# A change to a kernel

A Trainium2 kernel in raw Bass. Each change is traced through the code before it is run; then its result is given, and at the end why.

## The inputs

From the reference program:

~~~python
kernel_name = 'mk_pixart_seq_d1_seqx_r2_87c654'
~~~

The reference program's inputs, by name, type and shape:

~~~text
x: float32 [16, 224, 512]
cond_1024: float32 [16, 512]
ctx_1024: float32 [16, 750, 512]
L0_xcond_W_mod: float32 [512, 3072]
L0_xcond_b_mod: float32 [3072]
L0_xcond_W_qkv: float32 [512, 1536]
L0_xcond_b_qkv: float32 [1536]
L0_xcond_W_proj: float32 [512, 512]
L0_xcond_b_proj: float32 [512]
L0_xcond_W_qc: float32 [512, 512]
L0_xcond_b_qc: float32 [512]
L0_xcond_W_kvc: float32 [512, 1024]
L0_xcond_b_kvc: float32 [1024]
L0_xcond_W_cproj: float32 [512, 512]
L0_xcond_b_cproj: float32 [512]
L0_xcond_W_mlp1: float32 [512, 2048]
L0_xcond_b_mlp1: float32 [2048]
L0_xcond_W_mlp2: float32 [2048, 512]
L0_xcond_b_mlp2: float32 [512]
~~~

## The kernel

This version passes the check below. Parts that the changes do not touch are left out, as marked.

~~~python
from contextlib import ExitStack
import concourse.bass as bass
from concourse import mybir
ALU = mybir.AluOpType
ACT = mybir.ActivationFunctionType
F32 = mybir.dt.float32
F32R = mybir.dt.float32r
AX_X = mybir.AxisListType.X
P = 128
B, N, H = 16, 224, 512
S = 750
NH, HD = 16, 32
# ... lines 13 to 16 left out
ST, SN = 6, S // 6
# ... lines 18 to 22 left out
class Batch:
    def __init__(self, c, i=0):
        self.c, self.i = c, i
        self.par = c % 2
    def plus(self, d):
        return Batch(self.c + d, self.i)
    def index(self):
        return self.i * 2 + self.c
    def n(self, per, k):
        return self.i * (2 * per) + (self.c * per + k)
    def pair(self, per, k=0):
        return self.i * per + ((self.c // 2) * per + k)
# ... lines 35 to 75 left out
def condition_phase(nc, cond_t, w_mod, b_mod, gates, mod_t, ident):
    NM = 6 * H
    with ExitStack() as ctx:
        sb, ps, sem = alloc(nc, ctx, "condition")
        c_in = sb("c_in", [P, KC, B])
# ... lines 81 to 94 left out
        ORDER = [SHIFT_A, SCALE_A, SHIFT_M, SCALE_M, GATE_A, GATE_M]
        block = ctx.enter_context(nc.Block())
        @block.sync
        def _(sp):
            sp.dma_start(c_in[:], cond_t).then_inc(cond_in, 16)
# ... lines 100 to 107 left out
        def _(act):
            act.wait_ge(cond_in, 16)
            act.activation(c_exp[:], c_in[:], ACT.Exp, scale=-1.0).then_inc(exp_done, 1)
        @block.vector
        def _(dve):
# ... lines 113 to 117 left out
            dve.tensor_tensor(c_silu[:], c_in[:], c_inv[:], ALU.mult).then_inc(silu_done, 1)
            dve.wait_ge(bm_in, 16)
            for n, m in enumerate(ORDER):
                dve.wait_ge(acc_done, n + 1)
                at = slice(m * H, (m + 1) * H)
                one = 1.0 if m in (SCALE_A, SCALE_M) else 0.0
                dve.scalar_tensor_tensor(out=rows[:, at], in0=acc[m][0:B, :], scalar=one, in1=bm[:, at],
# ... lines 125 to 129 left out
        def _(pe):
# ... lines 131 to 137 left out
            for n, m in enumerate((SHIFT_A, SCALE_A, SHIFT_M, SCALE_M)):
                for k in range(KC):
                    at = (n * KC + k) * B
                    last = pe.transpose(cols[:, at:at + B], rows[:, m * H + k * P:m * H + (k + 1) * P], ident[0:B, 0:B])
            last.then_inc(cols_done, 1)
def split_weights(nc, phase, parts):
    RING = 4
    with ExitStack() as ctx:
# ... lines 146 to 157 left out
        def _(sp):
            for t, item in enumerate(items):
                src, _, _, st, _ = views(item, t % RING)
                wait(sp, low_done, t - RING + 1)
                sp.dma_start(st, src).then_inc(w_in[t % RING], 16)
        @block.scalar
        def _(act):
            for t, item in enumerate(items):
                _, hi, _, st, f = views(item, t % RING)
                act.wait_ge(w_in[t % RING], 16 * (t // RING + 1))
                act.activation(hi, st, ACT.Identity, scale=f).then_inc(high_done, 1)
        @block.vector
        def _(dve):
            for t, item in enumerate(items):
                _, hi, lo, st, f = views(item, t % RING)
                dve.wait_ge(high_done, t + 1)
                dve.scalar_tensor_tensor(out=lo, in0=st, scalar=f, in1=hi.bitcast(F32), op0=ALU.mult,
# ... lines 175 to 185 left out
def self_phase(nc, x, w_qkv, b_qkv_t, w_proj, b_proj, w_qc, b_qc_t, gates, x1, qc, mod_t, ident, select, neg_half, eps):
    with ExitStack() as ctx:
# ... lines 188 to 257 left out
        def _(sp):
# ... lines 259 to 280 left out
            def body(b, att, nxt, prv):
                a, z = b.plus(1), b.plus(-1)
                if prv:
                    load_res(z)
                if nxt and not (isinstance(b.i, int) and b.c == B - 2):
                    load_x(b.plus(2))
# ... lines 287 to 302 left out
        def _(pe):
            def trans_x(b):
                pe.wait_ge(xhat1, b.n(1, 1))
                for c in range(2):
                    for k in range(2):
                        for t in range(QT):
                            at = k * N + t * QN
                            last = pe.transpose(pj_ps[c][:, at:at + QN], x_in[:, t, (2 * c + k) * P:(2 * c + k + 1) * P], ident[0:QN, 0:QN])
                    last.then_inc(xT_ps, 1)
            def channels(c, w, first_chunk, src, done):
                for m in range(2):
                    at = (first_chunk + m) * P
                    for k in range(KC):
                        last = product(pe, pj_ps[c][:, m * N:(m + 1) * N], (w[0][:, k, at:at + P], w[1][:, k, at:at + P]),
                                       (src[0][:, k], src[1][:, k]), k == 0, k == KC - 1)
                last.then_inc(done, 1)
            def tokens(c, t, w, at, src, done):
                for k in range(KC):
                    last = product(pe, pj_ps[c][0:QN, :], tuple(s[:, k, t * QN:(t + 1) * QN] for s in src),
                                   (w[0][:, k, at:at + H], w[1][:, k, at:at + H]), k == 0, k == KC - 1)
# ... lines 323 to 333 left out
            def trans_p(b, h):
                pe.wait_ge(exped, b.n(NH, h + 1))
                wait(pe, pT_done, b.n(NH, h - 1))
                for kt in range(QT):
                    for t in range(QT):
                        at = kt * N + t * QN
                        last = pe.transpose(tr_ps[h % 2][0:QN, at:at + QN], pr[:, h % 2, t, kt * QN:(kt + 1) * QN], ident[0:QN, 0:QN])
# ... lines 341 to 360 left out
            def trans_y(b):
                pe.wait_ge(xhat2, b.n(1, 1))
                for c in range(2):
                    for k in range(2):
                        for t in range(QT):
                            at = k * N + t * QN
                            last = pe.transpose(pj_ps[c][:, at:at + QN], x_res[:, t, (2 * c + k) * P:(2 * c + k + 1) * P], ident[0:QN, 0:QN])
                    last.then_inc(yT_ps, 1)
            def body(b, att, nxt, prv):
                a, z = b.plus(1), b.plus(-1)
# ... lines 371 to 434 left out
        def _(dve):
            def stats(b, src, ready, value, st, mv, s_stats, s_mv):
                for t in range(QT):
                    dve.wait_ge(ready, value(t))
                    last = dve.bn_stats(st[:, t], src[:, t])
                last.then_inc(s_stats, 1)
                dve.wait_ge(s_stats, b.n(1, 1))
                dve.memset(turn[:], 0.0)
                for t in range(QT):
                    last = dve.bn_aggr(mv[:, t], st[:, t])
                last.then_inc(s_mv, 1)
            def neg_mean(b, mv, rs, nm, s_rstd, s_nmr):
                dve.wait_ge(s_rstd, b.n(1, 1))
                dve.scalar_tensor_tensor(out=nm[:], in0=mv[:, :, 0], scalar=-1.0, in1=rs[:], op0=ALU.mult, op1=ALU.mult).then_inc(s_nmr, 1)
# ... lines 449 to 457 left out
            def lows(b, c, high, low, bias, first_chunk):
                dve.wait_ge(high, b.n(2, c + 1))
                for m in range(2):
                    last = dve.scalar_tensor_tensor(out=nat[1][:, 2 * c + m], in0=pj_ps[c][:, m * N:(m + 1) * N],
                                                    scalar=bias[:, first_chunk + m:first_chunk + m + 1],
                                                    in1=nat[0][:, 2 * c + m].bitcast(F32), op0=ALU.add, op1=ALU.subtract)
                last.then_inc(low, 1)
# ... lines 465 to 498 left out
            def body(b, att, nxt, prv):
                a, z = b.plus(1), b.plus(-1)
                for h in range(NH):
# ... lines 502 to 514 left out
                    if nxt and h == 0:
                        stats(a, x_in, x_loaded, lambda t: a.n(16, 16), st1, mv1, stats1, mvs1)
                    if nxt and h == 1:
                        neg_mean(a, mv1, rs1, nm1, rstd1, nmr1)
# ... lines 519 to 528 left out
                    if prv and h == 9:
                        stats(z, y, summed, lambda t: z.n(2, t + 1), st2, mv2, stats2, mvs2)
                    if prv and h == 10:
                        neg_mean(z, mv2, rs2, nm2, rstd2, nmr2)
# ... lines 533 to 540 left out
            stats(a, x_in, x_loaded, lambda t: 16, st1, mv1, stats1, mvs1)
            neg_mean(a, mv1, rs1, nm1, rstd1, nmr1)
# ... lines 543 to 549 left out
        def _(act):
            def apply_ln(b, src, dst, rs, nm, s_nmr, s_out):
                act.wait_ge(s_nmr, b.n(1, 1))
                for t in range(QT):
                    last = act.activation(dst[:, t], src[:, t], ACT.Identity, bias=nm[:, t:t + 1], scale=rs[:, t:t + 1])
                last.then_inc(s_out, 1)
# ... lines 556 to 559 left out
            def highs(b, c, ready, high, bias, first_chunk):
                act.wait_ge(ready, b.n(2, c + 1))
                for m in range(2):
                    last = act.activation(nat[0][:, 2 * c + m], pj_ps[c][:, m * N:(m + 1) * N], ACT.Identity,
                                          bias=bias[:, first_chunk + m:first_chunk + m + 1])
                last.then_inc(high, 1)
# ... lines 566 to 569 left out
            def exps(b, h):
# ... lines 571 to 574 left out
                for t in range(QT):
                    last = act.activation(pr[:, h % 2, t], sc_ps[h % 2][0:QN, t * N:(t + 1) * N], ACT.Exp,
                                          bias=nmax[:, h % 2, t:t + 1], accum_out=rsum[:, (h // HPG) % 2, h % HPG, t:t + 1])
# ... lines 578 to 586 left out
            def highs_o(b):
                wait(act, c_ps, b.n(2, 0))
                for g in range(KC):
                    act.wait_ge(o_done, b.n(KC, g + 1))
                    act.activation(yT[0][:, g], ou[:, g], ACT.Identity, bias=bqkv[:, 2 * KC + g:2 * KC + g + 1]).then_inc(oT_h, 1)
# ... lines 592 to 596 left out
            def body(b, att, nxt, prv):
                a, z = b.plus(1), b.plus(-1)
                for h in range(NH):
# ... lines 600 to 609 left out
                    if nxt and h == 1:
                        apply_ln(a, x_in, x_in, rs1, nm1, nmr1, xhat1)
# ... lines 612 to 624 left out
                    if prv and h == 10:
                        apply_ln(z, y, x_res, rs2, nm2, nmr2, xhat2)
# ... lines 627 to 639 left out
            apply_ln(a, x_in, x_in, rs1, nm1, nmr1, xhat1)
# ... lines 641 to 650 left out
        def _(pool):
            def rstd(b, mv, ve, rs, s_mv, s_ve, s_rstd):
# ... lines 653 to 655 left out
                pool.tensor_tensor(rs[:], ve[:], neg_half[0:QN, 0:QT], ALU.pow).then_inc(s_rstd, 1)
# ... lines 657 to 667 left out
            def body(b, att, nxt, prv):
                a, z = b.plus(1), b.plus(-1)
# ... lines 670 to 680 left out
def cross_phase(nc, ctx_in_dram, w_kvc, b_kvc_t, qc, o_dram, ident, select, neg_half, eps):
    with ExitStack() as ctx:
# ... lines 683 to 691 left out
        vt = sb("vt", [SN, 2, ST, H])
        c_in = sb("c_in", [SN, ST, H])
        pr = sb("pr", [QN, 2, QT, S])
        prT = sb("prT", [SN, HPG, ST, N])
# ... lines 696 to 701 left out
        st = sb("st", [SN, ST, 6])
        turn = sb("turn", [1, 1])
        mv = sb("mv", [SN, ST, 2])
        ve, rs, nm = sb("ve", [SN, ST]), sb("rs", [SN, ST]), sb("nm", [SN, ST])
# ... lines 706 to 711 left out
        c_loaded, stats_done, mvs, vareps, rstd, nmr, chat = (sem(s) for s in ("c_loaded", "stats_done", "mvs", "vareps", "rstd", "nmr", "chat"))
# ... lines 713 to 715 left out
        k_stacked = [sem(f"k_stacked{g}") for g in range(KC)]
        q_stacked = [sem(f"q_stacked{g}") for g in range(KC)]
        scored_t = [sem(f"scored_t{t}") for t in range(QT)]
        maxed, exped, pT_ps = sem("maxed"), sem("exped"), sem("pT_ps")
        pT_dve, pT_act = sem("pT_dve"), sem("pT_act")
        pv_done, inverted, rT_ps, rT_done, rb_ps, rb_done, o_done = (sem(s) for s in ("pv_done", "inverted", "rT_ps", "rT_done", "rb_ps", "rb_done", "o_done"))
        o_out = [sem(f"o_out{i}") for i in range(2)]
        STACK, QSTACK = 16 * HPG * TERMS, 16 * TERMS
        HALVES = ((0, SHALF[0]), (SHALF[0], SHALF[1]))
        FILL = [[("c", 0), ("c", 1)], [("c", 2), ("c", 3)], [("c", 4), ("c", 5)], [("v", 0)],
                [("k", 0, 0)], [("k", 0, 1)], [("v", 1)], [("k", 1, 0)], [("k", 1, 1)], [("k", 2, 0)],
                [("k", 2, 1), ("v", 2)], [("v", 3)], [("k", 3, 0)], [("k", 3, 1)], [("v", 4)], [("v", 5)]]
        ORDER = [f for step in FILL for f in step]
        block = ctx.enter_context(nc.Block())
        def bodies(eng, body):
            body(Batch(0), True, True, False)
            body(Batch(1), True, True, True)
            with eng.Fori(0, (B - 4) // 2) as i:
                body(Batch(2, i), True, True, True)
                body(Batch(3, i), True, True, True)
            body(Batch(B - 2), True, True, True)
            body(Batch(B - 1), True, False, True)
            body(Batch(B), False, False, True)
        def bank_free(eng, b, fill):
            at = ORDER.index(fill)
            if at == 0:
                wait(eng, v_done, b.n(ST, 0))
                return
            kind, *where = ORDER[at - 1]
            if kind == "c":
                eng.wait_ge(cT_l, b.n(ST, where[0] + 1))
            elif kind == "k":
                eng.wait_ge(k_l, b.n(2 * KC, 2 * where[0] + where[1] + 1))
            else:
                eng.wait_ge(v_done, b.n(ST, where[0] + 1))
        def far(b):
            return not (isinstance(b.i, int) and b.c > B - 3)
        @block.sync
        def _(sp):
            def load_c(b):
                wait(sp, cT_ps, b.n(ST, 0))
                sp.dma_start(c_in[:], ctx_in_dram[bass.ds(b.index(), 1)].rearrange("a (t p) n -> p (a t) n", p=SN)).then_inc(c_loaded, 16)
            def load_q(b, g):
                wait(sp, scored_t[QT - 1], b.n(NH, HPG * (g + 1) - NH))
                for r, s in enumerate((0, 0, 1)):
                    src = qc[bass.ds(b.index(), 1), s, g * P:(g + 1) * P].rearrange("a (j d) t -> d (a j) t", d=HD)
                    sp.dma_start(qst[HD * r:HD * r + HD, g].bitcast(F32), src).then_inc(q_stacked[g], 16)
            def stack_k(b, g):
                sp.wait_ge(k_l, b.n(2 * KC, 2 * g + 2))
                wait(sp, scored_t[QT - 1], b.n(NH, HPG * (g + 1) - NH))
                for j in range(HPG):
                    for r, s in enumerate((0, 1, 0)):
                        sp.dma_start(kst[HD * r:HD * r + HD, g, j].bitcast(F32),
                                     nat[s][HD * j:HD * j + HD, g % 2].bitcast(F32)).then_inc(k_stacked[g], 16)
            def body(b, att, nxt, prv):
                a = b.plus(1)
                if far(b):
                    load_c(b.plus(2))
                for g in range(KC):
                    if nxt:
                        load_q(a, g)
                        stack_k(a, g)
            load_c(Batch(0))
            load_c(Batch(1))
            for g in range(KC):
                load_q(Batch(0), g)
            for g in range(KC):
                stack_k(Batch(0), g)
            bodies(sp, body)
        @block.tensor
        def _(pe):
            def fill_(b, fill):
                bank_free(pe, b, fill)
# ... lines 789 to 795 stand in the diff
                elif kind == "k":
                    g, half = where
                    pe.wait_ge(cT_l, b.n(ST, ST))
                    c0, cn = HALVES[half]
                    for k in range(KC):
                        last = product(pe, pj_ps[:, 0:cn], tuple(w[:, k, g * P:(g + 1) * P] for w in wkv),
                                       tuple(c[:, k, c0:c0 + cn] for c in cT), k == 0, k == KC - 1)
                    last.then_inc(k_ps, 1)
                else:
                    t, = where
                    pe.wait_ge(cT_l, b.n(ST, ST))
                    for k in range(KC):
                        last = product(pe, pj_ps[0:SN, :], tuple(c[:, k, t * SN:(t + 1) * SN] for c in cT),
                                       tuple(w[:, k, H:2 * H] for w in wkv), k == 0, k == KC - 1)
                    last.then_inc(v_ps, 1)
            def score(b, h):
                g, j = h // HPG, h % HPG
                if j == 0:
                    pe.wait_ge(k_stacked[g], b.n(STACK, STACK))
                    pe.wait_ge(q_stacked[g], b.n(QSTACK, QSTACK))
                for t in range(QT):
                    wait(pe, exped, b.n(NH * QT, h * QT + t - 1))
                    for c0, cn in HALVES:
                        last = pe.matmul(sc_ps[t][0:QN, SC0 + c0:SC0 + c0 + cn], qst[:, g, j, t * QN:(t + 1) * QN],
                                         kst[:, g, j, c0:c0 + cn], start=True, stop=True)
                    last.then_inc(scored_t[t], 1)
            def trans_p(b, h, c):
                if c == 0:
                    pe.wait_ge(exped, b.n(NH * QT, (h + 1) * QT))
                    wait(pe, pT_act, b.n(2 * NH, 2 * h - 1))
                if c == 1:
                    wait(pe, pT_act, b.n(2 * NH, 2 * h))
                if c == 2:
                    pe.wait_ge(pT_dve, b.n(NH, h + 1))
                for m in range(2):
                    for t in range(QT):
                        at = m * N + t * QN
                        kt = 2 * c + m
                        last = pe.transpose(tr_ps[(3 * h + c) % 2][0:SN, at:at + QN], pr[:, h % 2, t, kt * SN:(kt + 1) * SN], ident[0:QN, 0:QN])
                last.then_inc(pT_ps, 1)
            def pv(b, g):
                pe.wait_ge(pT_dve, b.n(NH, HPG * (g + 1)))
                pe.wait_ge(pT_act, b.n(2 * NH, 2 * HPG * (g + 1)))
                if g == 0:
                    pe.wait_ge(v_done, b.n(ST, ST))
                wait(pe, o_done, b.n(KC, g))
                for kt in range(ST):
                    for j in range(HPG):
                        ch = g * P + j * HD
                        last = pe.matmul(or_ps[HD * j:HD * j + HD, 0:N], vt[:, b.par, kt, ch:ch + HD], prT[:, j, kt],
                                         start=kt == 0, stop=kt == ST - 1)
                last.then_inc(pv_done, 1)
                pe.wait_ge(inverted, b.n(KC, g + 1))
                for t in range(QT):
                    last = pe.transpose(or_ps[0:HPG, R0 + t * QN:R0 + (t + 1) * QN], rinv[:, :, t], ident[0:QN, 0:QN])
                last.then_inc(rT_ps, 1)
            def spread(b, g):
                pe.wait_ge(rT_done, b.n(KC, g + 1))
                pe.matmul(or_ps[:, R0:R0 + N], select[:], rT[:], start=True, stop=True).then_inc(rb_ps, 1)
            def body(b, att, nxt, prv):
                a, z = b.plus(1), b.plus(-1)
                for h in range(NH):
                    if h == 1 and prv:
                        pv(z, KC - 1)
                    if h % HPG == 1 and h > 1 and att:
                        pv(b, h // HPG - 1)
                    for c in range(ST // 2):
                        if c == 2 and nxt:
                            fill_(a, FILL[h][0])
                        if h > 0 and att:
# ... lines 866 to 871 stand in the diff
                        spread(b, h // HPG - 1)
                    if h < NH - 1 and att:
# ... lines 874 to 895 stand in the diff
                last.then_inc(mvs, 1)
            def neg_mean(b, half):
                dve.wait_ge(rstd, b.n(2, half + 1))
                at = slice(3 * half, 3 * half + 3)
                dve.scalar_tensor_tensor(out=nm[:, at], in0=mv[:, at, 0], scalar=-1.0, in1=rs[:, at], op0=ALU.mult, op1=ALU.mult).then_inc(nmr, 1)
            def low(b, fill):
                kind, *where = fill
                if kind == "c":
                    t, = where
                    dve.wait_ge(cT_h, b.n(ST, t + 1))
                    at = slice(t * SN, (t + 1) * SN)
                    dve.tensor_tensor(cT[1][:, :, at], pj_ps[:, 0:KC * SN].rearrange("p (k n) -> p k n", k=KC),
                                      cT[0][:, :, at].bitcast(F32), ALU.subtract).then_inc(cT_l, 1)
                if kind == "k":
                    g, half = where
                    c0, cn = HALVES[half]
                    dve.wait_ge(k_h, b.n(2 * KC, 2 * g + half + 1))
                    dve.scalar_tensor_tensor(out=nat[1][:, g % 2, c0:c0 + cn], in0=pj_ps[:, 0:cn], scalar=bkv[:, g:g + 1],
                                             in1=nat[0][:, g % 2, c0:c0 + cn].bitcast(F32), op0=ALU.add, op1=ALU.subtract).then_inc(k_l, 1)
                if kind == "v":
                    t, = where
                    dve.wait_ge(v_ps, b.n(ST, t + 1))
                    wait(dve, pv_done, b.n(KC, -KC))
                    dve.tensor_copy(vt[:, b.par, t], pj_ps[0:SN, :]).then_inc(v_done, 1)
            def row_max(b, h, t):
                dve.wait_ge(scored_t[t], b.n(NH, h + 1))
                wait(dve, exped, b.n(NH * QT, (h - 2) * QT + t + 1))
                dve.tensor_reduce(nmax[:, h % 2, t:t + 1], sc_ps[t][0:QN, SC0:SC0 + S], AX_X, ALU.max, negate=True).then_inc(maxed, 1)
            def copy_p(b, h):
                dve.wait_ge(pT_ps, b.n(3 * NH, 3 * h + 1))
                if h % HPG == 0:
                    wait(dve, pv_done, b.n(KC, h // HPG))
                dve.tensor_copy(prT[:, h % HPG, 0:2], tr_ps[3 * h % 2][0:SN, 0:2 * N].rearrange("p (k t) -> p k t", k=2)).then_inc(pT_dve, 1)
            def invert(b, g):
                dve.wait_ge(exped, b.n(NH * QT, HPG * QT * (g + 1)))
                wait(dve, rT_ps, b.n(KC, g))
                dve.reciprocal(rinv[:], rsum[:, g % 2]).then_inc(inverted, 1)
            def normalize(b, g):
                dve.wait_ge(rb_done, b.n(KC, g + 1))
                wait(dve, o_out[g % 2], b.n(32, 16 * (g // 2)))
                dve.tensor_tensor(ou[:, g % 2], or_ps[:, 0:N], rb[:], ALU.mult).then_inc(o_done, 1)
            def body(b, att, nxt, prv):
                a, z = b.plus(1), b.plus(-1)
                for h in range(NH):
                    if h == 0 and prv:
                        invert(z, KC - 1)
                    if h % HPG == 0 and h > 0 and att:
                        invert(b, h // HPG - 1)
                    if h > 0 and att:
                        copy_p(b, h - 1)
                    if h == 0 and prv:
# ... lines 947 to 985 stand in the diff
                    t, = where
                    act.wait_ge(cT_ps, b.n(ST, t + 1))
                    if t == 0:
                        wait(act, v_ps, b.n(ST, 0))
                        wait(act, k_ps, b.n(2 * KC, 0))
                    act.copy(cT[0][:, :, t * SN:(t + 1) * SN], pj_ps[:, 0:KC * SN].rearrange("p (k n) -> p k n", k=KC)).then_inc(cT_h, 1)
                elif kind == "k":
                    g, half = where
                    c0, cn = HALVES[half]
                    act.wait_ge(k_ps, b.n(2 * KC, 2 * g + half + 1))
                    if half == 0:
                        if g >= 2:
                            act.wait_ge(k_stacked[g - 2], b.n(STACK, STACK))
                        else:
                            wait(act, k_stacked[g + 2], b.n(STACK, 0))
                    act.activation(nat[0][:, g % 2, c0:c0 + cn], pj_ps[:, 0:cn], ACT.Identity, bias=bkv[:, g:g + 1]).then_inc(k_h, 1)
            def exps(b, h):
                wait(act, pT_ps, b.n(3 * NH, 3 * (h - 1)))
                if h % HPG == 0:
                    wait(act, inverted, b.n(KC, h // HPG - 1))
                for t in range(QT):
                    act.wait_ge(maxed, b.n(NH * QT, h * QT + t + 1))
                    act.activation(pr[:, h % 2, t], sc_ps[t][0:QN, SC0:SC0 + S], ACT.Exp, bias=nmax[:, h % 2, t:t + 1],
                                   accum_out=rsum[:, (h // HPG) % 2, h % HPG, t:t + 1]).then_inc(exped, 1)
            def copy_p(b, h, c):
                act.wait_ge(pT_ps, b.n(3 * NH, 3 * h + c + 1))
                if h % HPG == 0 and c == 1:
                    wait(act, pv_done, b.n(KC, h // HPG))
                act.copy(prT[:, h % HPG, 2 * c:2 * c + 2], tr_ps[(3 * h + c) % 2][0:SN, 0:2 * N].rearrange("p (k t) -> p k t", k=2)).then_inc(pT_act, 1)
            def copy_rT(b, g):
                act.wait_ge(rT_ps, b.n(KC, g + 1))
                wait(act, rb_ps, b.n(KC, g))
                act.copy(rT[:], or_ps[0:HPG, R0:R0 + N]).then_inc(rT_done, 1)
            def copy_rb(b, g):
                act.wait_ge(rb_ps, b.n(KC, g + 1))
                wait(act, o_done, b.n(KC, g))
                act.copy(rb[:], or_ps[:, R0:R0 + N]).then_inc(rb_done, 1)
            def body(b, att, nxt, prv):
                a, z = b.plus(1), b.plus(-1)
                for h in range(NH):
                    for c in (1, 2):
                        if c == 2 and nxt:
                            high(a, FILL[h][0])
                        if h > 0 and att:
                            copy_p(b, h - 1, c)
                        if h == 0 and prv:
                            copy_p(z, NH - 1, c)
                    if h == 1 and prv:
                        copy_rT(z, KC - 1)
                    if h % HPG == 1 and h > 1 and att:
                        copy_rT(b, h // HPG - 1)
                    if h == 2 and prv:
# ... lines 1038 to 1057 stand in the diff
        def _(pool):
            def inverse_std(b, half):
                at = slice(3 * half, 3 * half + 3)
                pool.wait_ge(mvs, b.n(2, half + 1))
                pool.tensor_tensor(ve[:, at], mv[:, at, 1], eps[0:SN, 0:3], ALU.add).then_inc(vareps, 1)
                pool.wait_ge(vareps, b.n(2, half + 1))
                pool.tensor_tensor(rs[:, at], ve[:, at], neg_half[0:SN, 0:3], ALU.pow).then_inc(rstd, 1)
            def store(b, g):
                pool.wait_ge(o_done, b.n(KC, g + 1))
                pool.dma_start(o_dram[bass.ds(b.index(), 1), g * P:(g + 1) * P].rearrange("a p t -> p (a t)"), ou[:, g % 2]).then_inc(o_out[g % 2], 16)
            def body(b, att, nxt, prv):
# ... lines 1069 to 1083 stand in the diff
                    inverse_std(b, half)
            bodies(pool, body)
            for i in range(2):
                pool.wait_ge(o_out[i], 32 * B)
def mlp_phase(nc, x1, o_dram, b_vc_t, w_cproj, b_cproj, w_mlp1, b_mlp1_t, w_mlp2, b_mlp2, gates, out, mod_t, ident, neg_half, eps):
    MC = MLP // P
    PAIRS = MC // 2
    GR = 3
    with ExitStack() as ctx:
        sb, ps, sem = alloc(nc, ctx, "mlp")
        wcp = [sb(f"wcp_{s}", [P, KC, H], F32R) for s in "hl"]
        w1 = [sb(f"w1_{s}", [P, KC, MLP], F32R) for s in "hl"]
        w2 = [sb(f"w2_{s}", [P, MC, H], F32R) for s in "hl"]
        bv = sb("bv", [P, KC])
        b1 = sb("b1", [P, MC])
        bcp, b2 = sb("bcp", [QN, H]), sb("b2", [QN, H])
        rows = lambda v: v.rearrange("(a n) -> a n", a=1).broadcast_to([QN, H])
        load_columns(nc, "mlp", [(bv[:], b_vc_t), (b1[:], b_mlp1_t), (bcp[:], rows(b_cproj)), (b2[:], rows(b_mlp2))])
        split_weights(nc, "mlp", [(w_cproj, wcp[0], wcp[1], 1.0), (w_mlp1, w1[0], w1[1], 1.0), (w_mlp2, w2[0], w2[1], 1.0)])
        o_in = sb("o_in", [P, KC, N])
        oT = [sb(f"oT_{s}", [P, KC, N], F32R) for s in "hl"]
        x_in = sb("x_in", [QN, QT, H])
        x2 = sb("x2", [QN, 2, QT, H])
        y = sb("y", [QN, QT, H])
        gate = sb("gate", [QN, H])
        xv = sb("xv", [P, KC, N])
        xT = [sb(f"xT_{s}", [P, KC, N], F32R) for s in "hl"]
        hv = sb("hv", [P, 2, 2, N])
        hT = [sb(f"hT_{s}", [P, GR, 2, N], F32R) for s in "hl"]
        turn = sb("turn", [1, 1])
        st, mv = sb("st", [QN, QT, 6]), sb("mv", [QN, QT, 2])
        ve, rs, nm = sb("ve", [QN, QT]), sb("rs", [QN, QT]), sb("nm", [QN, QT])
        h_ps = [ps(f"h_ps{i}") for i in range(2)]
        a_ps = [ps(f"a_ps{i}") for i in range(2)]
        c_ps = [ps(f"c_ps{i}") for i in range(2)]
        t_ps = [ps(f"t_ps{i}") for i in range(2)]
        o_loaded, x_loaded, gate_loaded = sem("o_loaded"), sem("x_loaded"), sem("gate_loaded")
        oT_h, oT_l, cp_ps, cp_done, x2_done = (sem(s) for s in ("oT_h", "oT_l", "cp_ps", "cp_done", "x2_done"))
        stats_done, mvs, vareps, rstd, nmr, xhat = (sem(s) for s in ("stats_done", "mvs", "vareps", "rstd", "nmr", "xhat"))
        xT_ps, xT_v, xT_h, xT_l = sem("xT_ps"), sem("xT_v"), sem("xT_h"), sem("xT_l")
        h_mm, h_act, h_h, h_l, h_used = (sem(s) for s in ("h_mm", "h_act", "h_h", "h_l", "h_used"))
        y_done, gated, summed, out_done = (sem(s) for s in ("y_done", "gated", "summed", "out_done"))
        block = ctx.enter_context(nc.Block())
        def bodies(eng, body):
            body(Batch(0), True, True, False)
            body(Batch(1), True, True, True)
            with eng.Fori(0, (B - 4) // 2) as i:
                body(Batch(2, i), True, True, True)
                body(Batch(3, i), True, True, True)
            body(Batch(B - 2), True, True, True)
            body(Batch(B - 1), True, False, True)
            body(Batch(B), False, False, True)
        @block.sync
        def _(sp):
            def load(b):
                wait(sp, oT_l, b.n(KC, 0))
                sp.dma_start(o_in[:], o_dram[bass.ds(b.index(), 1)].rearrange("a (g p) t -> p (a g) t", p=P)).then_inc(o_loaded, 16)
                wait(sp, xT_ps, b.n(2, 0))
                sp.dma_start(x_in[:], x1[bass.ds(b.index(), 1)].rearrange("a (t p) n -> p (a t) n", p=QN)).then_inc(x_loaded, 16)
            def finish(b):
                wait(sp, gated, b.n(2, 0))
                sp.dma_start(gate[:], gates[1, bass.ds(b.index(), 1)].broadcast_to([QN, H])).then_inc(gate_loaded, 16)
                for t in range(QT):
                    sp.wait_ge(summed, b.n(2, t + 1))
                    sp.dma_start(out[bass.ds(b.index(), 1), t * QN:(t + 1) * QN].rearrange("a p n -> p (a n)"), y[:, t]).then_inc(out_done, 16)
            def body(b, att, nxt, prv):
                if prv:
                    finish(b.plus(-1))
                if nxt and not (isinstance(b.i, int) and b.c == B - 2):
                    load(b.plus(2))
            load(Batch(0))
            load(Batch(1))
# ... lines 1156 to 1158 left out
        def _(pe):
# ... lines 1160 to 1166 left out
            def trans_x(b):
                pe.wait_ge(xhat, b.n(1, 1))
                wait(pe, xT_v, b.n(1, 0))
                for c in range(2):
                    for k in range(2):
                        for t in range(QT):
                            at = k * N + t * QN
                            last = pe.transpose(t_ps[c][:, at:at + QN], x_in[:, t, (2 * c + k) * P:(2 * c + k + 1) * P], ident[0:QN, 0:QN])
                    last.then_inc(xT_ps, 1)
            def hidden(b, p):
# ... lines 1177 to 1179 left out
                for m in range(2):
                    at = (2 * p + m) * P
                    for k in range(KC):
                        last = product(pe, h_ps[p % 2][:, m * N:(m + 1) * N], tuple(w[:, k, at:at + P] for w in w1),
# ... lines 1184 to 1194 left out
            def body(b, att, nxt, prv):
                a = b.plus(1)
# ... lines 1197 to 1213 left out
        def _(dve):
# ... lines 1215 to 1223 left out
            def stats(b):
                for t in range(QT):
                    dve.wait_ge(x2_done, b.n(2, t + 1))
                    last = dve.bn_stats(st[:, t], x2[:, b.par, t])
                last.then_inc(stats_done, 1)
                dve.wait_ge(stats_done, b.n(1, 1))
                dve.memset(turn[:], 0.0)
                for t in range(QT):
                    last = dve.bn_aggr(mv[:, t], st[:, t])
                last.then_inc(mvs, 1)
            def neg_mean(b):
                dve.wait_ge(rstd, b.n(1, 1))
                dve.scalar_tensor_tensor(out=nm[:], in0=mv[:, :, 0], scalar=-1.0, in1=rs[:], op0=ALU.mult, op1=ALU.mult).then_inc(nmr, 1)
# ... lines 1237 to 1255 left out
            def body(b, att, nxt, prv):
                a, z = b.plus(1), b.plus(-1)
# ... lines 1258 to 1260 left out
                for p in range(PAIRS):
# ... lines 1262 to 1267 left out
                    if nxt and p == 4:
                        stats(a)
                    if nxt and p == 5:
                        neg_mean(a)
# ... lines 1272 to 1277 left out
            stats(a)
            neg_mean(a)
# ... lines 1280 to 1282 left out
        def _(act):
            def high_o(b):
                act.wait_ge(o_loaded, b.n(16, 16))
                wait(act, cp_ps, b.n(2, 0))
                for g in range(KC):
                    act.activation(oT[0][:, g], o_in[:, g], ACT.Identity, bias=bv[:, g:g + 1]).then_inc(oT_h, 1)
            def apply_ln(b):
                act.wait_ge(nmr, b.n(1, 1))
                for t in range(QT):
                    last = act.activation(x_in[:, t], x2[:, b.par, t], ACT.Identity, bias=nm[:, t:t + 1], scale=rs[:, t:t + 1])
                last.then_inc(xhat, 1)
# ... lines 1294 to 1297 left out
            def gelu(b, p):
                act.wait_ge(h_mm, b.n(PAIRS, p + 1))
                wait(act, h_l, b.n(PAIRS, p - 1))
                for m in range(2):
                    c = 2 * p + m
                    last = act.activation(hv[:, p % 2, m], h_ps[p % 2][:, m * N:(m + 1) * N], ACT.Gelu_apprx_tanh, bias=b1[:, c:c + 1])
                last.then_inc(h_act, 1)
            def body(b, att, nxt, prv):
                a = b.plus(1)
                for p in range(PAIRS):
# ... lines 1308 to 1311 left out
                    if nxt and p == 5:
                        apply_ln(a)
# ... lines 1314 to 1317 left out
            apply_ln(a)
# ... lines 1319 to 1321 left out
        def _(pool):
# ... lines 1323 to 1327 left out
            def inverse_std(b):
                pool.wait_ge(mvs, b.n(1, 1))
                pool.tensor_tensor(ve[:], mv[:, :, 1], eps[0:QN, 0:QT], ALU.add).then_inc(vareps, 1)
                pool.wait_ge(vareps, b.n(1, 1))
                pool.tensor_tensor(rs[:], ve[:], neg_half[0:QN, 0:QT], ALU.pow).then_inc(rstd, 1)
# ... lines 1333 to 1342 left out
            def front(b):
                for t in range(QT):
                    add_x1(b, t)
                inverse_std(b)
                low_x(b)
            def body(b, att, nxt, prv):
                if prv:
                    for t in range(QT):
                        gated_sum(b.plus(-1), t)
                if nxt:
                    front(b.plus(1))
# ... lines 1354 to 1394 left out
~~~

## The check

Each version is built for the chip and then run in the instruction-level simulator with its race detector on. The run must end, and the outputs must be finite and agree with the reference within bounds. A version can fail by a data race, a semaphore race, a deadlock, NaN or inf, wrong values, a read of memory that it has not written, or a refusal by the build. The simulator fills memory that was never written with NaN and refuses most reads of bytes that still belong to an earlier tile.

## Change 1, to the kernel above

~~~diff
--- before.py
+++ after.py
@@ -789,7 +789,7 @@
                 kind, *where = fill
                 if kind == "c":
                     t, = where
-                    pe.wait_ge(chat, b.n(2, t // 3 + 1))
+                    pe.wait_ge(chat, b.n(ST, t + 1))
                     for k in range(KC):
                         last = pe.transpose(pj_ps[:, k * SN:(k + 1) * SN], c_in[:, t, k * P:(k + 1) * P], ident[0:SN, 0:SN])
                     last.then_inc(cT_ps, 1)
@@ -866,6 +866,8 @@
                             trans_p(b, h - 1, c)
                         if h == 0 and prv:
                             trans_p(z, NH - 1, c)
+                    if nxt and len(FILL[h]) > 1:
+                        fill_(a, FILL[h][1])
                     if h == 2 and prv:
                         spread(z, KC - 1)
                     if h % HPG == 2 and h > 2 and att:
@@ -874,22 +876,19 @@
                         score(b, h + 1)
                     if h == NH - 1 and nxt:
                         score(a, 0)
-                    if nxt and len(FILL[h]) > 1:
-                        fill_(a, FILL[h][1])
             for f in ORDER:
                 fill_(Batch(0), f)
             score(Batch(0), 0)
             bodies(pe, body)
         @block.vector
         def _(dve):
-            def stats(b, half):
-                if half == 0:
+            def stats(b, t):
+                if t == 0:
                     dve.wait_ge(c_loaded, b.n(16, 16))
+                dve.bn_stats(st[:, t], c_in[:, t]).then_inc(stats_done, 1)
+            def aggregate(b, half):
                 at = range(3 * half, 3 * half + 3)
-                for t in at:
-                    last = dve.bn_stats(st[:, t], c_in[:, t])
-                last.then_inc(stats_done, 1)
-                dve.wait_ge(stats_done, b.n(2, half + 1))
+                dve.wait_ge(stats_done, b.n(ST, 3 * half + 3))
                 dve.memset(turn[:], 0.0)
                 for t in at:
                     last = dve.bn_aggr(mv[:, t], st[:, t])
@@ -947,39 +946,42 @@
                         copy_p(z, NH - 1)
                     if nxt:
                         low(a, FILL[h][0])
+                    if nxt and len(FILL[h]) > 1:
+                        low(a, FILL[h][1])
                     for t in range(QT):
                         if h < NH - 1 and att:
                             row_max(b, h + 1, t)
                         if h == NH - 1 and nxt:
                             row_max(a, 0, t)
-                    if nxt and len(FILL[h]) > 1:
-                        low(a, FILL[h][1])
                     if h == 3 and prv:
                         normalize(z, KC - 1)
                     if h % HPG == 3 and h > 3 and att:
                         normalize(b, h // HPG - 1)
-                    if far(b) and h in (8, 11):
-                        stats(b.plus(2), 0 if h == 8 else 1)
-                    if far(b) and h in (9, 12):
-                        neg_mean(b.plus(2), 0 if h == 9 else 1)
-            for half in range(2):
-                stats(Batch(0), half)
-                neg_mean(Batch(0), half)
+                    if far(b) and 3 <= h < 3 + ST:
+                        stats(b.plus(2), h - 3)
+                    if far(b) and h in (6, 9):
+                        aggregate(b.plus(2), h // 3 - 2)
+                    if far(b) and h in (7, 10):
+                        neg_mean(b.plus(2), h // 3 - 2)
+            def norm(b):
+                for t in range(ST):
+                    stats(b, t)
+                for half in range(2):
+                    aggregate(b, half)
+                    neg_mean(b, half)
+            norm(Batch(0))
             for f in ORDER:
                 low(Batch(0), f)
-            for half in range(2):
-                stats(Batch(1), half)
-                neg_mean(Batch(1), half)
+            norm(Batch(1))
             for t in range(QT):
                 row_max(Batch(0), 0, t)
             bodies(dve, body)
         @block.scalar
         def _(act):
-            def apply_ln(b, half):
-                act.wait_ge(nmr, b.n(2, half + 1))
-                for t in range(3 * half, 3 * half + 3):
-                    last = act.activation(c_in[:, t], c_in[:, t], ACT.Identity, bias=nm[:, t:t + 1], scale=rs[:, t:t + 1])
-                last.then_inc(chat, 1)
+            def apply_ln(b, t):
+                if t % 3 == 0:
+                    act.wait_ge(nmr, b.n(2, t // 3 + 1))
+                act.activation(c_in[:, t], c_in[:, t], ACT.Identity, bias=nm[:, t:t + 1], scale=rs[:, t:t + 1]).then_inc(chat, 1)
             def high(b, fill):
                 kind, *where = fill
                 if kind == "c":
@@ -1038,20 +1040,20 @@
                         copy_rb(z, KC - 1)
                     if h % HPG == 2 and h > 2 and att:
                         copy_rb(b, h // HPG - 1)
+                    if nxt and len(FILL[h]) > 1:
+                        high(a, FILL[h][1])
                     if h < NH - 1 and att:
                         exps(b, h + 1)
                     if h == NH - 1 and nxt:
                         exps(a, 0)
-                    if nxt and len(FILL[h]) > 1:
-                        high(a, FILL[h][1])
-                    if far(b) and h in (10, 13):
-                        apply_ln(b.plus(2), 0 if h == 10 else 1)
-            for half in range(2):
-                apply_ln(Batch(0), half)
+                    if far(b) and 8 <= h < 8 + ST:
+                        apply_ln(b.plus(2), h - 8)
+            for t in range(ST):
+                apply_ln(Batch(0), t)
             for f in ORDER:
                 high(Batch(0), f)
-            for half in range(2):
-                apply_ln(Batch(1), half)
+            for t in range(ST):
+                apply_ln(Batch(1), t)
             exps(Batch(0), 0)
             bodies(act, body)
         @block.gpsimd
@@ -1069,15 +1071,14 @@
                 z = b.plus(-1)
                 if prv:
                     store(z, KC - 1)
+                if far(b):
+                    inverse_std(b.plus(2), 0)
                 if att:
                     store(b, 0)
                 if far(b):
-                    inverse_std(b.plus(2), 0)
+                    inverse_std(b.plus(2), 1)
                 if att:
                     store(b, 1)
-                if far(b):
-                    inverse_std(b.plus(2), 1)
-                if att:
                     store(b, 2)
             for b in (Batch(0), Batch(1)):
                 for half in range(2):
~~~

### Trace

1. Hunks in order.
 - PE `fill_` kind "c": the wait on `chat` goes from `b.n(2, t // 3 + 1)` to `b.n(ST, t + 1)`.
 - PE body: the second fill of a step moves before `spread` and `score`. It touches `pj_ps` and `cT_l`/`k_l`.
 - DVE `stats` becomes per tile, with `stats_done` rising 6 per batch. `aggregate` is new and touches `st`, `mv`, `mvs`.
 - DVE body: the second `low` moves before `row_max`. Stats run at h 3..8, aggregate at 6 and 9, neg_mean at 7 and 10. The prologue uses `norm`.
 - ACT `apply_ln` becomes per tile, with `chat` rising 6 per batch.
 - ACT body: the second `high` moves before `exps`. apply_ln runs at h 8..13.
 - Pool: `inverse_std` 0 goes before `store(b, 0)`, and `inverse_std` 1 before `store(b, 1)`.

2. `chat` counts. ACT increments once per tile, so batch b, tile t brings it to 6b+t+1. PE waits `b.n(ST, t + 1)` = 6b+t+1. Batch 0 gives 1..6, batch 1 gives 7..12, and batch 15 gives 91..96. In the loop, `Batch(2, i)` with `plus(2)` gives c=4, hence 12i+24+t+1, which matches batch 2i+4. Producer and consumer agree, and no other printed wait names `chat`.

3. `stats_done` counts. `aggregate` waits `b.n(ST, 3 * half + 3)`: 6b+3, then 6b+6. At h=6, `stats(…, 3)` is issued just before aggregate 0, so four increments may exist. Can a wrong increment satisfy the value 3? All come from DVE, whose queue the Trainium skill's TensorE page calls strict FIFO, so the third increment belongs to tile 2. Half 0 reads `st` tiles 0..2 only. Half 1 at h=9 follows stats tile 5 at h=8. The RAW on `st` is closed by the semaphore wait, which matters because the skill says DVE's drain alone does not make a same-engine read-after-write safe.

4. Index arithmetic: `h // 3 - 2` gives 6→0, 9→1, 7→0, 10→1. `h - 3` over 3..8 gives 0..5, and `h - 8` over 8..13 gives 0..5. With NH = 16 all these steps exist. `far` is true for batches 0..13 (the loop covers 2..13), so b+2 reaches 15; `Batch(14)` has c=14 > 13 and skips.

5. `c_in` is one buffer. Is `stats(b.plus(2), 0)` at h=3 too early? It waits `c_loaded` at 16(b+3). SP's `load_c(b+2)` waits `cT_ps` at 6(b+2), meaning all six transposes of batch b+1. Those are FILL steps h=0,1,2 of PE in body b, and none depends on DVE work at h=3. SP reaches that load after the previous body's `stack_k(b, 3)`, which needs `k_l` from h=13 and scores issued at h=14 of the previous body. No cycle arises, and the DMA write follows every read by PE.

6. In-place apply. ACT tile t writes `c_in[:, t]` once `nmr` has reached its half. For t=0..2 the value 2b+1 implies aggregate 0, hence stats 0..2 complete. Could ACT write while DVE still reads tiles 3..5? Those are other bytes. Tile 3 (`t % 3 == 0`) waits for 2b+2, reached only after aggregate 1. Tiles 1, 2, 4, 5 follow on the same queue, behind the wait. PE waits separately for each tile it transposes.

7. Reuse of `st`, `mv`, `ve`, `rs`, `nm` by batch b+2: stats start only after `c_loaded`, which follows `cT_ps`, which follows `chat` of batch b+1, which follows ACT's last reads of `nm` and `rs`. Pool writes only after `mvs`, later still. Within one batch the halves use disjoint slices, and `mvs` still rises by two.

8. PE second fill, h=2 with FILL c4, c5. PE issues c4, `trans_p` c=2, c5, `spread`, `score(b, 3)`. For c5 `bank_free` needs `cT_l` of c4, so DVE `low(c4)`, so ACT `high(c4)`, which ACT issues before `copy_p` c=2 and `copy_rb`. Then ACT `copy_rb` waits `rb_ps` from the now later `spread`. Does that close a loop with `high(c5)` placed after `copy_rb`? PE's c5 fill and `spread` do not wait for `high(c5)`; spread needs `rT_done` from ACT at h=1. DVE's `low(c5)` waits for `high(c5)`, and `copy_rb` needs only `o_done` of an earlier group, normalized at an earlier step. It drains.

9. h=0: PE does c0 (waiting `v_done` of the previous batch), then `trans_p(z, 15, 2)`, which needs `pT_dve` from DVE's `copy_p(z, 15)`, issued before `low(c0)`. ACT does high c0, copy_p c=2, high c1, exps(b,1). DVE does low c0, low c1, row_max. `score(b, 1)` follows c1 on PE and waits for exps of head 0, already issued. Nothing waits on a later item. h=1 is like it: `pv(z, 3)` comes first and needs `inverted` from h=0 and the copies of h=0.

10. h=10: k(2,1), then v2. PE's v2 waits `k_l` = 8b'+6 (b' being batch a), from DVE's first low at h=10, fed by ACT's high before `copy_p` c=2. `high` for "v" does nothing. DVE `low(v2)` waits `v_ps`, issued before `spread`, and `pv_done` for batch b-1, finished at h=1. That passes, and row_max follows.

11. PSUM. The fill sequence into `pj_ps` remains ORDER, and each fill waits for the preceding fill's DVE reader, which itself waited for ACT's read in kinds c and k. PE, ACT and DVE thus never meet in that bank. `score` writes `sc_ps[t]` after exps has read it, and that wait is unchanged. `spread` writes `or_ps` after `rT_done`; the next `pv` waits `o_done`. The moves remove no wait.

12. Pool order: store(z,3), inv0, store(b,0), inv1, store(b,1), store(b,2). store(z,3) needs normalize at DVE h=3, issued before stats. inv0 needs `mvs` at h=6, and DVE neg_mean at h=7 needs inv0, with no store(b,0) in between. inv1 needs `mvs` at h=9; store(b,0) before it needs normalize at h=7. neg_mean 1 at h=10 therefore completes, before normalize(b,1) at h=11. `normalize(b, 2)` at h=15 waits `o_out[0]` from store(b,0), already issued. With inv1 left behind store(b,1), neg_mean at h=10 would have hung; the hunk's reordering prevents that.

13. ACT h=8 waits `nmr` from DVE h=7, and h=11 waits the one from h=10. DVE at those steps waits only on Pool and on ACT work from the same or earlier steps, so no back edge appears.

14. Prologue. DVE `norm(0)`: six stats, then aggregate 0, neg_mean 0, aggregate 1, neg_mean 1; Pool handles (0,0), (0,1) in that order. ACT applies tiles 0..5, then the highs. `norm(Batch(1))` follows the lows and waits `c_loaded` 32, which needs six transposes. ACT applies batch 1 after its highs, then `exps(Batch(0), 0)`. Every order matches its consumer.

15. Operands are the same tiles with the same shapes; nothing new is allocated and values are unchanged. The riskiest new access is the in-place `c_in[:, t]` write beside later stats and transposes, closed by `act.wait_ge(nmr, b.n(2, t // 3 + 1))` and `pe.wait_ge(chat, b.n(ST, t + 1))`. The riskiest ordering, Pool's, is closed in step 12. No fault was found, so the forecast is a pass.

Verdict before the run: it passes the check (chance of passing: 93 in 100).

### Result

The version passed the check.

## Why change 1 passed

A near version deadlocked:

~~~text
DeadlockException: Deadlock detected!
simulate(): machine quiescent with 17 timeline(s) still parked — deadlock:
  Core 0: DVE waits for PL, PL waits for DVE.
  The program has branches, so an instruction said to be still to come may never run.
  Core 0: DVE is stuck at I-11358 (TensorScalarPtr, kernel.py:899): cross_rstd (Sem104) is 5 and must be >= 6. PL I-14513 (TensorTensor, kernel.py:1066) would add 1, but comes 2 instructions after I-14509, where PL is stuck; 6 more instructions would add to it.
  Core 0: PL is stuck at I-14509 (DMACopy, kern
~~~

From that version to this one:

~~~diff
--- before.py
+++ after.py
@@ -1072,13 +1072,12 @@
                 if prv:
                     store(z, KC - 1)
+                if far(b):
+                    inverse_std(b.plus(2), 0)
                 if att:
                     store(b, 0)
                 if far(b):
-                    inverse_std(b.plus(2), 0)
+                    inverse_std(b.plus(2), 1)
                 if att:
                     store(b, 1)
-                if far(b):
-                    inverse_std(b.plus(2), 1)
-                if att:
                     store(b, 2)
             for b in (Batch(0), Batch(1)):
~~~

The easiest place to break is the circular dependence between DVE and Pool. In the body, DVE's `neg_mean(b.plus(2), 1)` now runs at h = 10. It waits for `rstd`, which Pool's `inverse_std(b.plus(2), 1)` raises. DVE issues `normalize(b, 1)` only at h = 11, and Pool's `store(b, 1)` waits for the `o_done` that it raises. Pool must therefore issue the second `inverse_std` before `store(b, 1)`, and `inverse_std(b.plus(2), 1)` now stands there.

The near version had it behind that store. Its message shows `cross_rstd` at 5 where 6 is needed. The prologue gives 4, half 0 of batch 2 gives 5, and half 1 would give 6, so DVE is in body(Batch(0)) at h = 10. Pool is stuck at a DMACopy, likely `store(b, 1)`, with the missing TensorTensor still to come behind it.

The earlier place of `inverse_std(b.plus(2), 0)` is not what saves the run. `store(b, 0)` needs `normalize(b, 0)`, which DVE issues at h = 7 before `neg_mean` of half 0, and in the near version `rstd` did reach 5. The rule comes from the code: each engine's stream blocks at its first unmet wait. The message confirms it.

On a chip. No chip run of this version is shown, and a pass in the simulator leaves that open.

The trace in hindsight. The forecast was right. Step 12 decided it: it names `neg_mean` at h = 10 against `store(b,1)` and `normalize(b,1)` at h = 11, and predicts the hang that the near version showed.

Step 13 is false in "DVE at those steps waits only on Pool and on ACT work". `row_max` waits for `scored_t` and `copy_p` for `pT_ps`, both raised by PE. Those PE items come from the same or earlier steps, so its conclusion stands.

The recounted values hold: `chat` 91..96 for batch 15, `k_l` 8b'+6 for v2, `c_loaded` 16(b+3). The pass settles, for the simulator, the doubts about the in-place `c_in` writes and the moved second fills. Several steps take `HPG` = 4 and `KC` = 4 and use the helper `wait`, all defined in left-out lines; the printed `FILL` and slices fit both values.

To carry over. When a step on one engine is moved earlier in a software pipeline, walk the partner engine's in-order stream and check that no wait standing before the needed instruction depends on work the first engine issues later than its new wait.
